# A change to a kernel

A Trainium2 kernel in Tile for eight cores. Each change is traced through the code before it is run; then its result is given, and at the end why.

## The reference

~~~python
import numpy as np
import jax
import jax.numpy as jnp
def _softmax(x, axis=-1):
    return jax.nn.softmax(x, axis=axis)
def _gelu(x):
    return jax.nn.gelu(x, approximate=True)
def _silu(x):
    return jax.nn.silu(x)
def _sigmoid(x):
    return jax.nn.sigmoid(x)
def _layernorm(x, axis=-1, eps=1e-05):
    m = jnp.mean(x, axis=axis, keepdims=True)
    v = jnp.var(x, axis=axis, keepdims=True)
    return (x - m) / jnp.sqrt(v + eps)
def _scatter_add(tgt, idx, src, axis=0):
    return tgt.at[idx].add(src)
def _segment_sum(src, seg, n):
    return jax.ops.segment_sum(src, seg, n)
kernel_name = 'mk_rec_standalone_d1_rec_r8_cd14e1'
def setup_float32(seed: int=0):
    np.random.seed(seed)
    _w = jnp.asarray
    def _rec_inputs():
        import jax
        import jax.numpy as jnp
        _rk = jax.random.key(0)
        r_F = -7.10856e-05 + 0.999911 * jax.random.normal(jax.random.fold_in(_rk, 1), (2048, 64, 128), jnp.float32)
        return r_F
    r_F = _rec_inputs()
    def _L0_rec_setup():
        import jax, jax.numpy as jnp
        import numpy as np
        B, NF, D = (1024, 64, 128)
        key = jax.random.key(0)
        k1, k2, k3, k4 = jax.random.split(key, 4)
        F = jax.random.normal(k1, (B, NF, D), dtype=jnp.float32)
        W = jax.random.normal(k2, (NF, NF, D), dtype=jnp.float32) * 0.05
        K_w = jax.random.normal(k3, (D, D), dtype=jnp.float32) * (1.0 / np.sqrt(D))
        Q_w = jax.random.normal(k4, (D, D), dtype=jnp.float32) * (1.0 / np.sqrt(D))
        return {'F': F, 'W': W, 'K_w': K_w, 'Q_w': Q_w}
    _L0_rec_all = _L0_rec_setup()
    _L0_rec_in = {k: v for k, v in _L0_rec_all.items() if k in ('W', 'K_w', 'Q_w')}
    del _L0_rec_all
    return {'r_F': r_F, 'L0_rec_W': _L0_rec_in['W'], 'L0_rec_K_w': _L0_rec_in['K_w'], 'L0_rec_Q_w': _L0_rec_in['Q_w']}
def reference_float32(r_F, L0_rec_W, L0_rec_K_w, L0_rec_Q_w):
    import jax
    import jax.numpy as jnp
    def _L0_rec_ref(F, W, K_w, Q_w):
        import jax, jax.numpy as jnp
        import numpy as np
        B, NF, D = (1024, 64, 128)
        Kf = jnp.einsum('bjd,ed->bje', F, K_w)
        S = jnp.einsum('bid,bjd->bij', F, Kf)
        out = jnp.einsum('bij,ijd->bid', S, W)
        out = out + jnp.einsum('bid,ed->bie', F, Q_w)
        return out
    y = _L0_rec_ref(r_F, L0_rec_W, L0_rec_K_w, L0_rec_Q_w)
    return y
_drawn_inputs = setup_float32
def setup_float32(seed=0):
    import zlib
    import numpy as np
    out = dict(_drawn_inputs(seed))
    spreads = {}
    factors = {}
    for name, (base, spread) in spreads.items():
        noise = np.random.default_rng([zlib.crc32(name.encode()), seed]).standard_normal(out[name].shape)
        drawn = base * np.exp(spread * noise) if base else spread * noise
        out[name] = jnp.asarray(drawn.astype(out[name].dtype))
    for name, factor in factors.items():
        out[name] = (out[name] * factor).astype(out[name].dtype)
    return out
def setup_inputs():
    return {k: jnp.asarray(v).astype(jnp.bfloat16) for k, v in setup_float32(0).items()}
def reference(**inputs):
    out = reference_float32(**{k: v.astype(jnp.float32) for k, v in inputs.items()})
    return jax.tree.map(lambda v: v.astype(jnp.bfloat16), out)
~~~

## The kernel

This version passes the check below.

~~~python
import contextlib
import numpy as np
from concourse import mybir
import concourse.bass as bass
from concourse.kernels.custom_comms.operand import get_peer_info
from concourse.libnrt import PhysicalAddress
from concourse.replica_groups import logical_to_physical_core_id
from concourse.masks import make_identity
BF = mybir.dt.bfloat16
F32 = mybir.dt.float32
NF, D = 64, 128
ROUNDS = [16] + [32] * 8
NE = 5
EARLY = sum(ROUNDS[:NE])
LATE = sum(ROUNDS[NE:])
RB = 3
def input_shard_spec():
    return {}
def diag(ap, step, n):
    l = [list(x) for x in ap.ap]
    return bass.AP(ap.tensor, ap.offset, l[:2] + [[step, n]] + l[2:])
def rank_pa(arm, rank):
    logical = arm.logical - arm.logical % 8 + rank
    phys = logical_to_physical_core_id(logical, arm.node_id_4)
    return PhysicalAddress.from_phys(phys, node_id=arm.node_id_4)
def kernel(tc, ins, outs):
    nc = tc.nc
    F, W, Kw, Qw = ins["r_F"], ins["L0_rec_W"], ins["L0_rec_K_w"], ins["L0_rec_Q_w"]
    out = outs[0]
    starts = np.cumsum([0] + ROUNDS)[:-1].tolist()
    NR = len(ROUNDS)
    with contextlib.ExitStack() as es:
        E = es.enter_context
        const = E(tc.sbuf_pool(name="const", bufs=1))
        fpool = E(tc.sbuf_pool(name="fpool", bufs=1))
        work = E(tc.sbuf_pool(name="work", bufs=2))
        loads = E(tc.sbuf_pool(name="loads", bufs=4))
        rpool = E(tc.sbuf_pool(name="rpool", bufs=1))
        psum = E(tc.psum_pool(name="psum", bufs=1))
        osb = [fpool.tile([128, nb // 2, D], BF, name=f"o{r}") for r, nb in enumerate(ROUNDS)]
        fts = {}
        def batch0(rank, r):
            if r < NE:
                return rank * EARLY + starts[r]
            return 8 * EARLY - LATE + rank * LATE + starts[r] - EARLY
        recv = [rpool.tile([128, 7, 16, D], BF, name=f"recv{k}") for k in range(RB)]
        wt = const.tile([128, 32, D], BF, name="wt")
        ksb = const.tile([128, D], BF, name="ksb")
        qsb = const.tile([128, D], BF, name="qsb")
        qT = const.tile([128, D], BF, name="qT")
        ident = const.tile([128, 128], BF, name="ident")
        warm = const.tile([128, 512], BF, name="warm")
        scr = const.tile([128, 8], BF, name="scr")
        def rows(x, b0, nb):
            if nb == 32:
                return x[b0:b0 + nb].rearrange("b (h t) d -> (b h) t d", t=16)
            return [x[b0:b0 + nb, k * 32:k * 32 + 32].rearrange("b (h t) d -> b h (t d)", t=4) for k in range(2)]
        def halves(buf):
            return [buf[:, k * 4:k * 4 + 4].rearrange("p t d -> p (t d)") for k in range(2)]
        fts[0] = fpool.tile([128, 8, D], BF, name="f0")
        fts[1] = loads.tile([128, 16, D], BF, name="f", tag="f")
        pid = nc.scalar.partition_id()
        lsem = {r: tc.alloc_semaphore(f"ld{r}") for r in range(2, NR)}
        def load_f(r):
            fts[r] = loads.tile([128, 16, D], BF, name="f", tag="f")
            n = ROUNDS[r]
            with tc.tile_critical(name=f"load{r}", done={(lsem[r], 16): [fts[r]]}):
                if r < NE:
                    nc.scalar.dma_start(out=fts[r][:], in_=rows(F[bass.ds(pid * EARLY + starts[r], n)], 0, n)
                                        ).then_inc(lsem[r], 16)
                else:
                    nc.scalar.dma_start(
                        out=fts[r][:], in_=rows(F[bass.ds(pid * LATE + batch0(0, r), n)], 0, n),
                        cond=(pid != 0), cond_hint=True).then_inc(lsem[r], 16)
        es.enter_context(tc.manual_schedule())
        def load_w(k, h, eng):
            i0 = k * 32 + h * 16
            eng.dma_start(out=wt[h * 64:h * 64 + 64, k * 16:k * 16 + 16],
                          in_=W[i0:i0 + 16].rearrange("i j d -> j i d"))
        NC = NR - RB
        cc = E(tc.collective(replica_groups=[list(range(8))], shared_outs=[x[:] for x in recv],
                             sems=NR + NC + 1, alternate_barrier_sems=True))
        make_identity(nc, ident[:])
        nc.vector.memset(warm[:], 0.0)
        nc.scalar.copy(scr[:], warm[:, 0:8])
        for arm in tc.SwitchCoreId([mybir.EngineType.SP], n=128):
            me = arm.logical % 8
            for k in range(2):
                nc.sync.dma_start(out=halves(fts[0])[k], in_=rows(F, batch0(me, 0), 16)[k])
            nc.sync.dma_start(out=ksb[:], in_=Kw[:, :])
            load_w(0, 0, nc.sync)
            load_w(0, 1, nc.sync)
            nc.sync.dma_start(out=qsb[:], in_=Qw[:, :])
            load_w(1, 0, nc.sync)
            load_w(1, 1, nc.sync)
            nc.sync.dma_start(out=fts[1][:], in_=rows(F, batch0(me, 1), 32))
        st = {16: [], 32: []}
        for nb, k in ((16, 0), (32, 0), (32, 1)):
            st[nb].append(const.tile([128, 32, 128], BF, name=f"st{nb}_{k}"))
        nc.vector.memset(st[16][0][:].bitcast(F32), 0.0)
        nc.gpsimd.memset(st[32][0][:].bitcast(F32), 0.0)
        nc.gpsimd.memset(st[32][1][:].bitcast(F32), 0.0)
        def evac(e, o, i):
            if e == 0:
                nc.vector.tensor_copy(o, i)
            else:
                nc.scalar.copy(o, i)
        pw = psum.tile([128, 512], F32, name="pw", tag="o1")
        def filler(n):
            for _ in range(n):
                nc.tensor.matmul(pw[:, 0:128], warm[:, 0:128], warm[:, 0:128], start=True, stop=True)
        filler(18)
        ctx = {}
        use = {nb: 0 for nb in st}
        def begin(r):
            nb = ROUNDS[r]
            c = dict(nb=nb, T=nb // 2, nih=128 // nb, A=64 // nb, g={})
            c["ft"] = work.tile([128, nb, 64], BF, name="ft", tag="ft")
            c["ftc"] = c["ft"][:].rearrange("d b i -> d (b i)")
            if nb == 32:
                v = c["ft"][:].rearrange("d b (h t) -> d (b h) t", t=16)
                c["cols"] = [v[:, :, t] for t in range(16)]
                c["grp"] = [v[:, :, k * 4:k * 4 + 4].rearrange("d p t -> d t p") for k in range(4)]
            else:
                v = c["ft"][:].rearrange("d b (k h t) -> d k b h t", k=2, t=4)
                c["grp"] = [v[:, k].rearrange("d b h t -> d t b h") for k in range(2)]
                c["fq"] = work.tile([128, 8, 128], BF, name="fq", tag="fq")
                c["cols"] = [c["fq"][:, t, :] for t in range(8)]
            c["S"] = st[nb][use[nb] % len(st[nb])]
            use[nb] += 1
            ctx[r] = c
        def TR(r, k):
            c = ctx[r]
            p = psum.tile([128, 4, 128], BF, name="pft", tag=f"ft{k % 2}")
            for t in range(4):
                nc.tensor.transpose(p[:, t, :], fts[r][:, k * 4 + t, :], ident[:])
            if c["nb"] == 32:
                evac(k % 2, c["grp"][k], p[:])
            else:
                evac(k % 2, c["grp"][k], p[:].rearrange("d t (b h) -> d t b h", h=8))
                nc.gpsimd.tensor_copy(c["fq"][:, k * 4:k * 4 + 4].rearrange("d t (b h) -> d t b h", h=8), c["grp"][k])
        def G(r, ch):
            c = ctx[r]
            pg = psum.tile([128, 512], F32, name="pg", tag=f"g{ch % 2}")
            nc.tensor.matmul(pg[:], ksb[:], c["ftc"][:, ch * 512:(ch + 1) * 512], start=True, stop=True)
            c["g"][ch] = work.tile([128, 512], BF, name="g", tag=f"g{ch % 2}")
            evac(ch % 2, c["g"][ch][:], pg[:])
        def SS(r, ch):
            c = ctx[r]
            A, e, g = c["A"], ch % 2, c["g"][ch]
            ps = psum.tile([128, 4, 128], F32, name="ps", tag=f"s{e}")
            for q in range(4):
                b = ch * 512 + q * 128
                nc.tensor.matmul(ps[:, q, :], c["ftc"][:, b:b + 128], g[:, q * 128:q * 128 + 128],
                                 start=(q == 0), stop=(q == 3))
            S = c["S"]
            for k in range(2):
                for bp in range(2):
                    for ihp in range(2):
                        hs = slice(ihp * 64, ihp * 64 + 64)
                        c0 = bp * 64 + k * 32 + ihp * 16
                        src = ps[bp * 64:bp * 64 + 64, :, c0:c0 + 16]
                        b0 = ch * 8 + bp
                        if A == 2:
                            dst = S[hs, k * 16:k * 16 + 16].rearrange("p u (b h) -> p h b u", h=4)[:, k * 2 + ihp, b0:ch * 8 + 8:2]
                            evac(e, dst, src)
                        else:
                            src = src.rearrange("p q (a t) -> p q a t", t=4)
                            base = S[hs, k * 16:k * 16 + 4].rearrange("p t (b h) -> p h b t", h=8)[:, ihp * 4, b0:ch * 8 + 8:2]
                            dst = diag(base, 4 * 128 + 1, 4)
                            evac(e, dst, src)
        def O(r, k):
            c = ctx[r]
            A, T = c["A"], c["T"]
            po = psum.tile([128, 4, 128], F32, name="po", tag=f"o{k % 2}")
            if c["nb"] == 32:
                ws = lambda t: [k * 4 + t, 16 + k * 4 + t]
            else:
                ws = lambda t: [k * 16 + a * 4 + t for a in range(4)]
            for t in range(4):
                for n, i in enumerate(ws(t)):
                    nc.tensor.matmul(po[:, t, :], c["S"][:, i, :], wt[:, i, :], start=(t == 0 and n == 0), stop=False)
            for t in range(4):
                nc.tensor.matmul(po[:, t, :], c["cols"][k * 4 + t], qT[:], start=False, stop=(t == 3))
            evac(k % 2, osb[r][:, k * 4:k * 4 + 4, :], po[:])
        def seq_tr(r):
            return [lambda k=k: TR(r, k) for k in range(ROUNDS[r] // 8)]
        def seq_gs(r):
            C = ROUNDS[r] // 8
            l = [lambda: G(r, 0)]
            for ch in range(1, C):
                l.append(lambda ch=ch: G(r, ch))
                l.append(lambda ch=ch: SS(r, ch - 1))
            l.append(lambda: SS(r, C - 1))
            return l
        begin(0)
        TR(0, 0)
        TR(0, 1)
        filler(5)
        G(0, 0)
        G(0, 1)
        pq = psum.tile([128, 128], BF, name="pq", tag="ft0")
        nc.tensor.transpose(pq[:], qsb[:], ident[:])
        filler(4)
        SS(0, 0)
        SS(0, 1)
        filler(4)
        nc.vector.tensor_copy(qT[:], pq[:])
        load_f(2)
        for r in range(NR):
            K = ROUNDS[r] // 8
            os_ = [lambda k=k: O(r, k) for k in range(K)]
            nxt = []
            if r + 1 < NR:
                begin(r + 1)
                nxt = seq_tr(r + 1) + seq_gs(r + 1)
            if r == 0:
                seq = os_ + nxt
            else:
                seq, n = [], len(nxt)
                for k in range(K):
                    seq.append(os_[k])
                    seq += nxt[k * n // K:(k + 1) * n // K]
            for j, x in enumerate(seq):
                x()
            if r + 3 < NR:
                load_f(r + 3)
        def store(rank, r, buf):
            nb = ROUNDS[r]
            dst = rows(out, batch0(rank, r), nb)
            if nb == 32:
                SP.dma_start(out=dst, in_=buf)
            else:
                for k in range(2):
                    SP.dma_start(out=dst[k], in_=halves(buf)[k])
        SP = nc.sync
        rs, cs, done = cc.sems[:NR], cc.sems[NR:NR + NC], cc.sems[-1]
        for arm in tc.SwitchCoreId([mybir.EngineType.Pool, mybir.EngineType.SP], n=128):
            me = arm.logical % 8
            if me == 0:
                infos = [(rank_pa(arm, q), get_peer_info(arm.pa, rank_pa(arm, q)).peer_dma_mask)
                         for q in range(1, 8)]
                tot = sum(bin(get_peer_info(pa, arm.pa).peer_dma_mask).count("1") for pa, _ in infos)
                cc.wait_entry_barrier(synchronizes=[x[:] for x in recv])
                def arrive(r):
                    cc.wait_inc(rs[r], tot, acquire=[recv[r % RB][:]])
                for r in range(RB):
                    arrive(r)
                for r in range(NR):
                    T = ROUNDS[r] // 2
                    buf = recv[r % RB]
                    if r < NE:
                        store(0, r, osb[r][:])
                    for q in range(1, 8):
                        store(q, r, buf[:, q - 1, 0:T])
                    if r < NC:
                        for pa, m in infos:
                            cc.remote_sem_update(cs[r], pid=pa.pnc, routing_id=pa.rid,
                                                 dma_engine_mask=m & -m, release=[buf[:]], local_sem=done)
                        arrive(r + RB)
                cc.wait_inc(done, 7 * NC, block_collective=True)
            else:
                dst = rank_pa(arm, 0)
                m = get_peer_info(arm.pa, dst).peer_dma_mask
                for r in range(NR):
                    T = ROUNDS[r] // 2
                    if r >= RB:
                        cc.wait_inc(cs[r - RB], 1, block_collective=True)
                    cc.remote_dma(recv[r % RB][:, me - 1, 0:T], osb[r][:], remote_sem=rs[r], pid=dst.pnc,
                                  routing_id=dst.rid, dma_engine_mask=m)
~~~

## The check

Each version is built for the chip and then run in the instruction-level simulator with its race detector on. The run must end, and the outputs must be finite and agree with the reference within bounds. A version can fail by a data race, a semaphore race, a deadlock, NaN or inf, wrong values, a read of memory that it has not written, or a refusal by the build. The simulator fills memory that was never written with NaN and refuses most reads of bytes that still belong to an earlier tile. Tile gives a tile its slot at its first write; tiles of one tag take their slots in the order in which the code first writes them, while other ready work may be reordered; a deadlock over slots is found when the kernel is built.

## Change 1, to the kernel above

~~~diff
--- before.py
+++ after.py
@@ -8,14 +8,20 @@
 from concourse.masks import make_identity
 BF = mybir.dt.bfloat16
 F32 = mybir.dt.float32
+ET = mybir.EngineType
 NF, D = 64, 128
-ROUNDS = [16] + [32] * 8
-NE = 5
+ROUNDS = [16, 16, 16] + [32] * 7
+NE = 6
+NR = len(ROUNDS)
+STARTS = np.cumsum([0] + ROUNDS)[:-1].tolist()
 EARLY = sum(ROUNDS[:NE])
 LATE = sum(ROUNDS[NE:])
 RB = 3
+FBUFS = 4
 def input_shard_spec():
     return {}
+def widx(x):
+    return ((x >> 2) & 1) * 16 + (x >> 3) * 4 + (x & 3)
 def diag(ap, step, n):
     l = [list(x) for x in ap.ap]
     return bass.AP(ap.tensor, ap.offset, l[:2] + [[step, n]] + l[2:])
@@ -23,83 +29,81 @@
     logical = arm.logical - arm.logical % 8 + rank
     phys = logical_to_physical_core_id(logical, arm.node_id_4)
     return PhysicalAddress.from_phys(phys, node_id=arm.node_id_4)
+def batch0(rank, r):
+    if r < NE:
+        return rank * EARLY + STARTS[r]
+    return 8 * EARLY - LATE + rank * LATE + STARTS[r] - EARLY
+def rows(x, b0, nb):
+    return x[b0:b0 + nb].rearrange("b (h t) d -> (b h) t d", t=nb // 2)
 def kernel(tc, ins, outs):
     nc = tc.nc
     F, W, Kw, Qw = ins["r_F"], ins["L0_rec_W"], ins["L0_rec_K_w"], ins["L0_rec_Q_w"]
     out = outs[0]
-    starts = np.cumsum([0] + ROUNDS)[:-1].tolist()
-    NR = len(ROUNDS)
     with contextlib.ExitStack() as es:
         E = es.enter_context
         const = E(tc.sbuf_pool(name="const", bufs=1))
-        fpool = E(tc.sbuf_pool(name="fpool", bufs=1))
-        work = E(tc.sbuf_pool(name="work", bufs=2))
-        loads = E(tc.sbuf_pool(name="loads", bufs=4))
+        opool = E(tc.sbuf_pool(name="opool", bufs=1))
+        work = E(tc.sbuf_pool(name="work", bufs=1))
+        loads = E(tc.sbuf_pool(name="loads", bufs=1))
         rpool = E(tc.sbuf_pool(name="rpool", bufs=1))
         psum = E(tc.psum_pool(name="psum", bufs=1))
-        osb = [fpool.tile([128, nb // 2, D], BF, name=f"o{r}") for r, nb in enumerate(ROUNDS)]
-        fts = {}
-        def batch0(rank, r):
-            if r < NE:
-                return rank * EARLY + starts[r]
-            return 8 * EARLY - LATE + rank * LATE + starts[r] - EARLY
+        osb = [opool.tile([128, nb // 2, D], BF, name=f"o{r}") for r, nb in enumerate(ROUNDS)]
         recv = [rpool.tile([128, 7, 16, D], BF, name=f"recv{k}") for k in range(RB)]
         wt = const.tile([128, 32, D], BF, name="wt")
+        wsh = const.tile([128, 4, D], BF, name="wsh")
         ksb = const.tile([128, D], BF, name="ksb")
         qsb = const.tile([128, D], BF, name="qsb")
         qT = const.tile([128, D], BF, name="qT")
         ident = const.tile([128, 128], BF, name="ident")
         warm = const.tile([128, 512], BF, name="warm")
         scr = const.tile([128, 8], BF, name="scr")
-        def rows(x, b0, nb):
-            if nb == 32:
-                return x[b0:b0 + nb].rearrange("b (h t) d -> (b h) t d", t=16)
-            return [x[b0:b0 + nb, k * 32:k * 32 + 32].rearrange("b (h t) d -> b h (t d)", t=4) for k in range(2)]
-        def halves(buf):
-            return [buf[:, k * 4:k * 4 + 4].rearrange("p t d -> p (t d)") for k in range(2)]
-        fts[0] = fpool.tile([128, 8, D], BF, name="f0")
-        fts[1] = loads.tile([128, 16, D], BF, name="f", tag="f")
+        fts = {}
+        def f_tile(r):
+            T = ROUNDS[r] // 2
+            bufs = 3 if T == 8 else FBUFS
+            fts[r] = loads.tile([128, T, D], BF, name=f"f{T}", tag=f"f{T}", bufs=bufs)
+        n_first = sum(1 for nb in ROUNDS[:NE] if nb == 16) + FBUFS
+        n_first = min(n_first, NE)
+        for r in range(n_first):
+            f_tile(r)
         pid = nc.scalar.partition_id()
-        lsem = {r: tc.alloc_semaphore(f"ld{r}") for r in range(2, NR)}
+        lsem = {r: tc.alloc_semaphore(f"ld{r}") for r in range(n_first, NR)}
         def load_f(r):
-            fts[r] = loads.tile([128, 16, D], BF, name="f", tag="f")
+            f_tile(r)
             n = ROUNDS[r]
             with tc.tile_critical(name=f"load{r}", done={(lsem[r], 16): [fts[r]]}):
                 if r < NE:
-                    nc.scalar.dma_start(out=fts[r][:], in_=rows(F[bass.ds(pid * EARLY + starts[r], n)], 0, n)
-                                        ).then_inc(lsem[r], 16)
+                    nc.scalar.dma_start(
+                        out=fts[r][:], in_=rows(F[bass.ds(pid * EARLY + STARTS[r], n)], 0, n)).then_inc(lsem[r], 16)
                 else:
                     nc.scalar.dma_start(
                         out=fts[r][:], in_=rows(F[bass.ds(pid * LATE + batch0(0, r), n)], 0, n),
                         cond=(pid != 0), cond_hint=True).then_inc(lsem[r], 16)
-        es.enter_context(tc.manual_schedule())
-        def load_w(k, h, eng):
-            i0 = k * 32 + h * 16
-            eng.dma_start(out=wt[h * 64:h * 64 + 64, k * 16:k * 16 + 16],
-                          in_=W[i0:i0 + 16].rearrange("i j d -> j i d"))
+        E(tc.manual_schedule())
         NC = NR - RB
-        cc = E(tc.collective(replica_groups=[list(range(8))], shared_outs=[x[:] for x in recv],
-                             sems=NR + NC + 1, alternate_barrier_sems=True))
+        cc = E(tc.collective(replica_groups=[list(range(8))], shared_outs=[x[:] for x in recv] + [wt[:]],
+                             sems=NR + NC + 2, alternate_barrier_sems=True))
+        rs, cs, done, wsem = cc.sems[:NR], cc.sems[NR:NR + NC], cc.sems[-2], cc.sems[-1]
         make_identity(nc, ident[:])
         nc.vector.memset(warm[:], 0.0)
         nc.scalar.copy(scr[:], warm[:, 0:8])
-        for arm in tc.SwitchCoreId([mybir.EngineType.SP], n=128):
+        st = {nb: [const.tile([128, 32, 128], BF, name=f"st{nb}_{k}") for k in range(2)] for nb in (16, 32)}
+        nc.vector.memset(st[16][0][:], 0.0)
+        nc.gpsimd.memset(st[16][1][:], 0.0)
+        for arm in tc.SwitchCoreId([ET.SP], n=128):
             me = arm.logical % 8
-            for k in range(2):
-                nc.sync.dma_start(out=halves(fts[0])[k], in_=rows(F, batch0(me, 0), 16)[k])
+            nc.sync.dma_start(out=fts[0][:], in_=rows(F, batch0(me, 0), 16))
+            for h in range(2):
+                i0 = h * 32 + (me % 4) * 8 + (me // 4) * 4
+                nc.sync.dma_start(out=wsh[h * 64:h * 64 + 64], in_=W[i0:i0 + 4].rearrange("i j d -> j i d"))
             nc.sync.dma_start(out=ksb[:], in_=Kw[:, :])
-            load_w(0, 0, nc.sync)
-            load_w(0, 1, nc.sync)
             nc.sync.dma_start(out=qsb[:], in_=Qw[:, :])
-            load_w(1, 0, nc.sync)
-            load_w(1, 1, nc.sync)
-            nc.sync.dma_start(out=fts[1][:], in_=rows(F, batch0(me, 1), 32))
-        st = {16: [], 32: []}
-        for nb, k in ((16, 0), (32, 0), (32, 1)):
-            st[nb].append(const.tile([128, 32, 128], BF, name=f"st{nb}_{k}"))
-        nc.vector.memset(st[16][0][:].bitcast(F32), 0.0)
-        nc.gpsimd.memset(st[32][0][:].bitcast(F32), 0.0)
-        nc.gpsimd.memset(st[32][1][:].bitcast(F32), 0.0)
+            for r in range(1, n_first):
+                nc.sync.dma_start(out=fts[r][:], in_=rows(F, batch0(me, r), ROUNDS[r]))
+        inc = cc.remote_dma_broadcast_einops(wt[:].rearrange("p (r u) d -> p r (u d)", r=8),
+                                             wsh[:].rearrange("p u d -> p (u d)"),
+                                             remote_sem=wsem, repeat="R p f -> S p R f")
+        cc.wait_inc(wsem, inc, acquire=[wt[:]])
         def evac(e, o, i):
             if e == 0:
                 nc.vector.tensor_copy(o, i)
@@ -109,137 +113,115 @@
         def filler(n):
             for _ in range(n):
                 nc.tensor.matmul(pw[:, 0:128], warm[:, 0:128], warm[:, 0:128], start=True, stop=True)
-        filler(18)
         ctx = {}
-        use = {nb: 0 for nb in st}
         def begin(r):
             nb = ROUNDS[r]
             c = dict(nb=nb, T=nb // 2, nih=128 // nb, A=64 // nb, g={})
-            c["ft"] = work.tile([128, nb, 64], BF, name="ft", tag="ft")
+            c["ft"] = work.tile([128, nb, 64], BF, name="ft", tag="ft", bufs=3)
             c["ftc"] = c["ft"][:].rearrange("d b i -> d (b i)")
-            if nb == 32:
-                v = c["ft"][:].rearrange("d b (h t) -> d (b h) t", t=16)
-                c["cols"] = [v[:, :, t] for t in range(16)]
-                c["grp"] = [v[:, :, k * 4:k * 4 + 4].rearrange("d p t -> d t p") for k in range(4)]
-            else:
-                v = c["ft"][:].rearrange("d b (k h t) -> d k b h t", k=2, t=4)
-                c["grp"] = [v[:, k].rearrange("d b h t -> d t b h") for k in range(2)]
-                c["fq"] = work.tile([128, 8, 128], BF, name="fq", tag="fq")
-                c["cols"] = [c["fq"][:, t, :] for t in range(8)]
-            c["S"] = st[nb][use[nb] % len(st[nb])]
-            use[nb] += 1
+            c["ftf"] = c["ft"][:].rearrange("d b (h t) -> d (b h) t", t=c["T"])
+            c["S"] = st[nb][sum(1 for x in ROUNDS[:r] if x == nb) % 2]
             ctx[r] = c
         def TR(r, k):
             c = ctx[r]
             p = psum.tile([128, 4, 128], BF, name="pft", tag=f"ft{k % 2}")
             for t in range(4):
                 nc.tensor.transpose(p[:, t, :], fts[r][:, k * 4 + t, :], ident[:])
-            if c["nb"] == 32:
-                evac(k % 2, c["grp"][k], p[:])
-            else:
-                evac(k % 2, c["grp"][k], p[:].rearrange("d t (b h) -> d t b h", h=8))
-                nc.gpsimd.tensor_copy(c["fq"][:, k * 4:k * 4 + 4].rearrange("d t (b h) -> d t b h", h=8), c["grp"][k])
+            evac(k % 2, c["ftf"][:, :, k * 4:k * 4 + 4].rearrange("d p t -> d t p"), p[:])
         def G(r, ch):
             c = ctx[r]
             pg = psum.tile([128, 512], F32, name="pg", tag=f"g{ch % 2}")
             nc.tensor.matmul(pg[:], ksb[:], c["ftc"][:, ch * 512:(ch + 1) * 512], start=True, stop=True)
-            c["g"][ch] = work.tile([128, 512], BF, name="g", tag=f"g{ch % 2}")
+            c["g"][ch] = work.tile([128, 512], BF, name="g", tag=f"g{ch % 2}", bufs=2)
             evac(ch % 2, c["g"][ch][:], pg[:])
         def SS(r, ch):
             c = ctx[r]
-            A, e, g = c["A"], ch % 2, c["g"][ch]
+            A, T, nih, e, g = c["A"], c["T"], c["nih"], ch % 2, c["g"][ch]
             ps = psum.tile([128, 4, 128], F32, name="ps", tag=f"s{e}")
             for q in range(4):
                 b = ch * 512 + q * 128
                 nc.tensor.matmul(ps[:, q, :], c["ftc"][:, b:b + 128], g[:, q * 128:q * 128 + 128],
                                  start=(q == 0), stop=(q == 3))
-            S = c["S"]
-            for k in range(2):
+            n = T // (2 if r == 0 else 1)
+            for t0 in range(0, T, n):
                 for bp in range(2):
                     for ihp in range(2):
                         hs = slice(ihp * 64, ihp * 64 + 64)
-                        c0 = bp * 64 + k * 32 + ihp * 16
-                        src = ps[bp * 64:bp * 64 + 64, :, c0:c0 + 16]
+                        c0 = bp * 64 + ihp * 32
+                        src = ps[bp * 64:bp * 64 + 64, :, c0:c0 + 32].rearrange(
+                            "p q (a t) -> p q a t", a=A)[:, :, :, t0:t0 + n]
                         b0 = ch * 8 + bp
-                        if A == 2:
-                            dst = S[hs, k * 16:k * 16 + 16].rearrange("p u (b h) -> p h b u", h=4)[:, k * 2 + ihp, b0:ch * 8 + 8:2]
-                            evac(e, dst, src)
-                        else:
-                            src = src.rearrange("p q (a t) -> p q a t", t=4)
-                            base = S[hs, k * 16:k * 16 + 4].rearrange("p t (b h) -> p h b t", h=8)[:, ihp * 4, b0:ch * 8 + 8:2]
-                            dst = diag(base, 4 * 128 + 1, 4)
-                            evac(e, dst, src)
+                        base = c["S"][hs, t0:t0 + n].rearrange("p t (b h) -> p h b t", h=nih)[
+                            :, ihp * A, b0:ch * 8 + 8:2]
+                        evac(e, diag(base, T * 128 + 1, A), src)
         def O(r, k):
             c = ctx[r]
-            A, T = c["A"], c["T"]
+            A, T, S = c["A"], c["T"], c["S"]
             po = psum.tile([128, 4, 128], F32, name="po", tag=f"o{k % 2}")
-            if c["nb"] == 32:
-                ws = lambda t: [k * 4 + t, 16 + k * 4 + t]
-            else:
-                ws = lambda t: [k * 16 + a * 4 + t for a in range(4)]
             for t in range(4):
-                for n, i in enumerate(ws(t)):
-                    nc.tensor.matmul(po[:, t, :], c["S"][:, i, :], wt[:, i, :], start=(t == 0 and n == 0), stop=False)
+                for a in range(A):
+                    x = a * T + k * 4 + t
+                    nc.tensor.matmul(po[:, t, :], S[:, x, :], wt[:, widx(x), :], start=(t == 0 and a == 0), stop=False)
             for t in range(4):
-                nc.tensor.matmul(po[:, t, :], c["cols"][k * 4 + t], qT[:], start=False, stop=(t == 3))
+                nc.tensor.matmul(po[:, t, :], c["ftf"][:, :, k * 4 + t], qT[:], start=False, stop=(t == 3))
             evac(k % 2, osb[r][:, k * 4:k * 4 + 4, :], po[:])
-        def seq_tr(r):
-            return [lambda k=k: TR(r, k) for k in range(ROUNDS[r] // 8)]
-        def seq_gs(r):
-            C = ROUNDS[r] // 8
-            l = [lambda: G(r, 0)]
-            for ch in range(1, C):
-                l.append(lambda ch=ch: G(r, ch))
-                l.append(lambda ch=ch: SS(r, ch - 1))
-            l.append(lambda: SS(r, C - 1))
-            return l
+        def C(r):
+            return ROUNDS[r] // 8
+        filler(18)
         begin(0)
         TR(0, 0)
         TR(0, 1)
-        filler(5)
+        filler(6)
         G(0, 0)
         G(0, 1)
+        filler(8)
+        SS(0, 0)
+        SS(0, 1)
+        begin(1)
+        TR(1, 0)
+        TR(1, 1)
         pq = psum.tile([128, 128], BF, name="pq", tag="ft0")
         nc.tensor.transpose(pq[:], qsb[:], ident[:])
-        filler(4)
-        SS(0, 0)
-        SS(0, 1)
-        filler(4)
         nc.vector.tensor_copy(qT[:], pq[:])
-        load_f(2)
+        zero = warm[:].unsqueeze(1).to_broadcast([128, 8, 512])
+        for k in range(2):
+            nc.vector.tensor_copy(st[32][k][:].rearrange("p (a b) d -> p a (b d)", a=8), zero)
+        G(1, 0)
+        def spread(lists):
+            items = []
+            for j, l in enumerate(lists):
+                for i, x in enumerate(l):
+                    items.append(((i + (j + 1) / (len(lists) + 1)) / len(l), j, x))
+            return [x for _, _, x in sorted(items, key=lambda z: z[:2])]
+        loaded = n_first
         for r in range(NR):
-            K = ROUNDS[r] // 8
-            os_ = [lambda k=k: O(r, k) for k in range(K)]
-            nxt = []
+            ss, tr, o, g = [], [], [], []
             if r + 1 < NR:
-                begin(r + 1)
-                nxt = seq_tr(r + 1) + seq_gs(r + 1)
-            if r == 0:
-                seq = os_ + nxt
-            else:
-                seq, n = [], len(nxt)
-                for k in range(K):
-                    seq.append(os_[k])
-                    seq += nxt[k * n // K:(k + 1) * n // K]
-            for j, x in enumerate(seq):
-                x()
-            if r + 3 < NR:
-                load_f(r + 3)
+                ss = [lambda ch=ch: SS(r + 1, ch) for ch in range(C(r + 1))]
+                g = [lambda ch=ch: G(r + 1, ch) for ch in range(1, C(r + 1))]
+            if r + 2 < NR:
+                begin(r + 2)
+                tr = [lambda k=k: TR(r + 2, k) for k in range(C(r + 2))]
+            o = [lambda k=k: O(r, k) for k in range(C(r))]
+            n = max(len(ss), len(tr), len(o))
+            for c in range(n):
+                for l in (ss, tr, o):
+                    for x in l[c * len(l) // n:(c + 1) * len(l) // n]:
+                        x()
+                if c < len(g):
+                    g[c]()
+            if r + 2 < NR:
+                G(r + 2, 0)
+            if loaded < NR and r >= 1:
+                load_f(loaded)
+                loaded += 1
+        SP = nc.sync
         def store(rank, r, buf):
-            nb = ROUNDS[r]
-            dst = rows(out, batch0(rank, r), nb)
-            if nb == 32:
-                SP.dma_start(out=dst, in_=buf)
-            else:
-                for k in range(2):
-                    SP.dma_start(out=dst[k], in_=halves(buf)[k])
-        SP = nc.sync
-        rs, cs, done = cc.sems[:NR], cc.sems[NR:NR + NC], cc.sems[-1]
-        for arm in tc.SwitchCoreId([mybir.EngineType.Pool, mybir.EngineType.SP], n=128):
+            SP.dma_start(out=rows(out, batch0(rank, r), ROUNDS[r]), in_=buf)
+        for arm in tc.SwitchCoreId([ET.Pool, ET.SP], n=128):
             me = arm.logical % 8
             if me == 0:
-                infos = [(rank_pa(arm, q), get_peer_info(arm.pa, rank_pa(arm, q)).peer_dma_mask)
-                         for q in range(1, 8)]
+                infos = [(rank_pa(arm, q), get_peer_info(arm.pa, rank_pa(arm, q)).peer_dma_mask) for q in range(1, 8)]
                 tot = sum(bin(get_peer_info(pa, arm.pa).peer_dma_mask).count("1") for pa, _ in infos)
                 cc.wait_entry_barrier(synchronizes=[x[:] for x in recv])
                 def arrive(r):
~~~

### Trace

1. Hunks in order.
 - Constants: `ROUNDS = [16, 16, 16] + [32] * 7`, `NE = 6`, `FBUFS = 4`, `widx`. `batch0` and `rows` become global, with one pattern for both round sizes.
 - Pools: `opool`, `work` (per-tile bufs) and `loads` with tags `f8` (3) and `f16` (4). New tile `wsh`. `n_first` rounds are loaded by SP, the rest by `load_f`.
 - Collective: `wt` is shared, there are two more semaphore roles (`done`, `wsem`), and each core loads an eighth of W and broadcasts it.
 - `st`: two tiles per round size; the 32 pair is zeroed by a vector copy from `warm`.
 - `begin`, `TR`, `SS` and `O` are unified over `T` and `A`; `fq` is gone.
 - Pipeline: TR runs two rounds ahead, SS one ahead. The stores use `rows`.

2. Batch cover. EARLY = 48 + 3*32 = 144 and LATE = 4*32 = 128. The sum 8*144 + 7*128 = 2048. Rank 1, round 6 starts at 1152 - 128 + 128 + 144 - 144 = 1152, directly after the early block. Rank 7, round 9 ends at 2048. The cover is exact.

3. W layout. Rank r holds `i0 = h*32 + (r%4)*8 + (r//4)*4`, four rows, in `wt` columns 4r..4r+3. For x = 13, `widx` gives 1*16 + 1*4 + 1 = 21, so r = 5 and u = 1, and i = h*32 + 8 + 4 + 1 = h*32 + 13. For x = 31 it gives 16 + 12 + 3 = 31, so r = 7 and i = h*32 + 24 + 4 + 3 = h*32 + 31. `widx` is right.

4. SS indices. For nb = 16: T = 8, A = 4, nih = 8. Source column `ihp*32 + a*8 + t` goes to row a*8 + t and column b*8 + ihp*4 + a, through step `T*128 + 1`. O uses x = a*T + k*4 + t, which is the same row. For nb = 32 the step is 16*128 + 1 and the column b*4 + ihp*2 + a. Source dims are p, q, a, t; destination dims are p, b, a, t; both have 4, A, n. `rows` puts partition b*nih + h, which agrees with the S columns and `ftf`. Every block is rewritten on each use, and zeros remain elsewhere because the sizes have separate tiles.

5. Zeroing of `st[32]`: are bytes missed? View [128, 8, 512] covers 32*128 elements, and `warm` has 512 zeros. The copies are traced before SS(3, 0), which is in iteration r = 2. `st[16][1]` is cleared by gpsimd before SS(1, 0). Tile orders both pairs. Covered.

6. Slots of `ft` and `g`. In iteration r the rounds r, r+1 and r+2 live in three `ft` slots, and `begin(r+2)` first writes after O(r-1) was issued. For r = 2, c = 0 runs SS(3,0), TR(4,0), G(3,1); c = 1 runs SS(3,1), TR(4,1), O(2,0), G(3,2). At the end G(4,0) takes a `g0` slot after SS(3,2). At r = 1, c = 0 there is no SS, so G(2,1) simply leads. No cycle over slots. PSUM tags remain o0, o1, ft0, ft1, g0, g1, s0, s1: eight banks, with `pq` in ft0.

7. SBUF space per partition: const is about 44,064 bytes (wt 8192, wsh 1024, four small tiles 1024, warm 1024, st 32768, scr). The o tiles take 34,816, work 16,384, loads 6,144 + 16,384 = 22,528 and recv 86,016. The sum is about 203,808 against the roughly 208 KiB (212,992) that the Trainium skill gives on its SBUF page. It fits, with about 9 KB free.

8. Broadcast. Does anything read `wt` before it arrives? `cc.wait_inc(wsem, inc, acquire=[wt[:]])` precedes every O in the code. `wsh` is written by both halves (partitions 0..63 and 64..127) before the broadcast reads it. Whether the helper itself meets the entry handshake lies in code not printed. `rs`, `cs`, `done` and `wsem` occupy 10 + 7 + 1 + 1 = 19 entries, which equals `NR + NC + 2`; none overlap.

9. Output handshake. Rounds 0..2 land in recv 0..2. Round 3 on a sender waits `cs[0] >= 1`, raised by core 0 after its stores of round 0. `done` totals 7*NC = 49, one per peer and released round. The structure closes with NR = 10.

10. Load slots. `n_first` = 3 + 4 = 7, clipped by `min(n_first, NE)` to 6. The rounds loaded by SP are then 0, 1, 2 (three `f8` slots) and 3, 4, 5 (three of four `f16` slots). One `f16` slot has no writer yet. The first `load_f` is at r = 1 with `loaded = 6`. Since 6 is not below NE, the branch carries `cond=(pid != 0)`.

11. Who writes `fts[6]` on core 0? The condition is false there, so the DMA moves nothing. In the version before, rounds 1..4 were unconditional and filled all four `f` slots, so the late rounds on core 0 found old finite values. Now only three `f16` tiles are written before the first conditional one. The untouched slot is free at that point, needs no wait, and is the natural one for tile 6. The slot of tile 3 is also releasable, as TR(3, 3) was issued in iteration 1; the allocator's choice between two free slots is not printed.

12. Following the fresh slot. In iteration 4, TR(6, k) runs on all cores, since no guard surrounds it: `nc.tensor.transpose(p[:, t, :], fts[r][:, k * 4 + t, :], ident[:])`. On core 0 it reads bytes never written, which the simulator holds as NaN. The NaN goes on to `evac`. Core 0 stores its own `osb` only for `r < NE`, so DRAM output stays clean, but the NaN arises in the compute on the way. Tiles 7, 8 and 9 take slots vacated by written tiles.

13. Weighing. Indices, space, slots and semaphores agree. The one fault is the fourth `f16` slot, first taken by a load that core 0 skips, which rests on the slot order. The expected outcome is NaN met by the transposes of round 6 on core 0. The same event could be named a never-written read; the NaN fill makes the non-finite report more likely. A pass remains possible if the allocator reuses tile 3's slot.

Verdict before the run: it produces NaN or inf (chance of passing: 35 in 100).

### Result

The version produced NaN or inf.

~~~text
concourse.bass_interp.WorkerFailure: Worker process crashed during simulation: 1 (exit code 1)
Worker 1 raised bass_rust.NonfiniteError: pft_2001 has 65536 nan elements, 100%
~~~

## Trying a fix

Steps 10 to 12 found this: the 65536 elements are one whole `pft` tile, 128*4*128, likely round 6 on core 0. Suffix 2001 does not identify the round. The clip to `NE` leaves the fourth `f16` slot unfilled; dropping it keeps `FBUFS = 4` and all prefetch.

~~~diff
--- before.py
+++ after.py
@@ -64,5 +64,5 @@
             fts[r] = loads.tile([128, T, D], BF, name=f"f{T}", tag=f"f{T}", bufs=bufs)
         n_first = sum(1 for nb in ROUNDS[:NE] if nb == 16) + FBUFS
-        n_first = min(n_first, NE)
+        n_first = min(n_first, NR)
         for r in range(n_first):
             f_tile(r)
~~~

`n_first` becomes 7, so SP fills three `f8` and four `f16` slots unconditionally. Core 0 reads batches 1024 to 1055, which are valid, and discards that result. The conditional loads are then 7, 8 and 9, traced after the transposes of tiles 3, 4 and 5, in slots already holding finite data. Space is unchanged. The remaining risk is the entry handshake of the broadcast into `wt` or another race hidden so far; a pass is likelier. Chance of passing: 77 in 100.

The patched version passed the check.

The run confirms that nothing non-finite remains once SP also loads round 6; it was not run on a chip. The patch cures the read of unwritten bytes, since all seven load slots are now filled unconditionally. It changes what core 0 transposes in round 6, not what the kernel stores, because core 0 discards that result in both versions. Core 0 gives up skipping the load of round 6 and still computes rounds 7 to 9 on leftovers. "dropping it": the edit keeps the `min`, now against `NR`, where 7 is below 10.

## Why change 1 failed

The deciding rule is the check's stated NaN fill for memory never written: a skipped load leaves its slot as it was. The earlier kernel was protected because its unconditional rounds 1 to 4 filled all four `f` slots. Core 0 stores its own `osb[r]` only under `if r < NE`, so on a chip these late results would be discarded (not run).

The trace in hindsight. The forecast was right. Steps 10 to 12 decided it. Step 6 is false in "so G(2,1) simply leads": at r = 1 the list `tr` has four entries and n = 4, so c = 0 runs TR(3,0) first, then G(2,1). This does not touch the fault. Steps 11 and 13 left the choice between two free slots open; the all-NaN tile shows that a slot holding no finite data was read, and the naming doubt of step 13 closes as a non-finite report. Step 8 rested on a helper that is not printed; the patched version passed with it unchanged. Step 1 is false in "two more semaphore roles (`done`, `wsem`)": `done` was already `cc.sems[-1]` in the version before, and only `wsem` is added, as `NR + NC + 1` becoming `NR + NC + 2` shows; this does not touch the fault.

To carry over. When a change alters the buffer count of a tag or the number of unconditional first loads, count whether every slot is written before a conditional load that some core skips can take it while that core still reads the tile.
